# Modulated Mamba block, then two layers of windowed attention and gated FFN

A Trainium2 kernel in raw Bass, and a series of changes to it. Each change is traced through the code, then its result is given.

The kernel first runs a Mamba block over four batches, parks its result in DRAM, and reuses one SBUF arena for two layers of windowed attention and FFN. In the second phase body `I` of a layer projects queries, keys and values of one token-shifted batch in a loop over `st`, then runs scores, softmax and weighting in a loop over `g`, while the FFN of the previous batch `J` is woven into the same steps. PE writes the eight PSUM banks, ACT and DVE empty them, Pool does part of the elementwise work, and SP issues most loads. Each engine runs its own instruction stream, and counted semaphores order every hand-over; several counts carry a fixed offset for buffers that are free at the start.

## The inputs

The reference program's inputs, by name, type and shape:

~~~text
L0_attn_x: float32 [4, 1024, 128]
L0_attn_ln_w: float32 [128]
L0_attn_ln_b: float32 [128]
L0_attn_W_in: float32 [128, 512]
L0_attn_conv_w: float32 [256, 1, 4]
L0_attn_conv_b: float32 [256]
L0_attn_W_xproj: float32 [256, 136]
L0_attn_W_dt: float32 [8, 256]
L0_attn_b_dt: float32 [256]
L0_attn_A_log: float32 [256, 64]
L0_attn_D: float32 [256]
L0_attn_W_out: float32 [256, 128]
L0_ffn_wqkv: float32 [2, 128, 1536]
L0_ffn_q_scale: float32 [2, 64]
L0_ffn_k_scale: float32 [2, 64]
L0_ffn_wo: float32 [2, 512, 128]
L0_ffn_ln_g: float32 [2, 128]
L0_ffn_ln_b: float32 [2, 128]
L0_ffn_w1: float32 [2, 128, 682]
L0_ffn_b1: float32 [2, 682]
L0_ffn_w2: float32 [2, 341, 128]
L0_ffn_b2: float32 [2, 128]
L0_c: float32 [4, 128]
L0_wmod: float32 [128, 768]
~~~

## The kernel

This version passes the check below. Parts that the changes do not touch are left out, as marked.

~~~python
from contextlib import ExitStack
import numpy as np
import concourse.bass as bass
from concourse import mybir
F32 = mybir.dt.float32
BF16 = mybir.dt.bfloat16
ALU = mybir.AluOpType
ACT = mybir.ActivationFunctionType
AX = mybir.AxisListType.X
P = 128
NB = 4
L = 1024
BANK = 512
NC2 = L // BANK
D = 128
HALVES = 2
DI = HALVES * P
NS = 64
TAPS = 4
RANK = D // 16
GRP = 32
NG = 2 * NS // GRP
LAYERS = 2
HEADS = 8
DH = 64
WIN = 64
NW = L // WIN
PAIRS = HEADS // 2
INNER = HEADS * DH
HID = int(D * 4 * 2 / 3)
FB = 3
FROWS = [min(P, HID - P * f) for f in range(FB)]
TOK = L // P
BLOCKS = 2 * PAIRS
STEPS = NC2 * BLOCKS
QUAD = 4
GROUPS = PAIRS * NW // QUAD
CQ = NW // NC2
TILES = BANK // P
LAG = 3
EPS = 1e-5
GELU = "gelu_and_others"
EXP = "exp_and_others"
LOG = "natural_log"
LN2 = float(np.log(2.0))
NORM_SHIFT = 20
LN_SLACK = 2e-7
class Steps:
    def __init__(self, eng, sem):
        self.eng, self.sem, self.base, self.k, self.outer = eng, sem, 0, 0, []
    def done(self, inst):
        inst.then_inc(self.sem, 1)
        self.k += 1
    def wait(self):
        self.eng.wait_ge(self.sem, self.base + self.k)
    def enter(self, var, per):
        self.outer.append((self.base, self.k, per))
        self.base, self.k = self.base + self.k + var * per, 0
    def leave(self, times):
        base, k, per = self.outer.pop()
        assert self.k == per, (self.k, per)
        self.base, self.k = base, k + per * times
LN_AT = {3: ("dev", 0), 5: ("var", 0), 7: ("norm", 0), 8: ("dev", 1), 10: ("var", 1), 12: ("norm", 1)}
FFN_AT = {1: ("ag", 0, 0), 2: ("ag", 0, 1), 3: ("ag", 0, 2), 7: ("w2", 0, 0),
          8: ("ag", 1, 0), 9: ("ag", 1, 1), 10: ("ag", 1, 2), 16: ("w2", 1, 0)}
GELU_AT = {4: 0, 12: 1}
WO_AT = 11
NORM_AT = (8, 10, 11)
INV_AT = (13, 14, 15, 16)
FINAL_AT = {3: (0,), 4: (1, 2), 5: (3,), 6: (4,), 7: (5,), 8: (6,), 9: (7,)}
VECS = {"ln_w": 1, "ln_b": 1, "c": NB, "conv_b": HALVES, "b_dt": HALVES, "D": HALVES, "qk": 4 * LAYERS,
        "ln_g": LAYERS, "ln_b2": LAYERS, "b2": LAYERS, "b1": 2 * FB * LAYERS}
def adaln_block(nc, x, vecs, W_in, conv_w, W_xproj, W_dt, A_log, W_out, wqkv, wo, w1, w2, wmod,
                k_ident, k_centre, k_heads, k_spread, k_select, k_mask, k_tables, out):
    with ExitStack() as ctx:
        def sb(name, shape, dt=F32):
            return ctx.enter_context(nc.sbuf_tensor(name, shape, dt))
        def sem(name):
            return ctx.enter_context(nc.semaphore(name))
        ps = ctx.enter_context(nc.psum_tensor("ps", [P, 8, BANK], F32))
        def banks(first, n=NC2, rows=slice(0, P)):
            return ps[rows, first:first + n, :].rearrange("p a b -> p (a b)")
# ... lines 83 to 104 left out
        ARENA = 44100
        arena = sb("arena", [P, ARENA])
        used = [0]
        def carve(n):
            a = arena[:, used[0]:used[0] + n]
            used[0] += n
            assert used[0] <= ARENA, used[0]
            return a
        def carve3(a, n):
            return carve(a * n).rearrange("p (a n) -> p a n", a=a)
# ... lines 115 to 131 left out
        A = carve3(HALVES, NS)
# ... lines 133 to 139 left out
        BC_BANKS = (4, 6, 2, 0)
        def left(g, rows):
            return hC[g // 2][rows, g % 2, :]
        used[0] = 0
        w_qkv = carve(3 * INNER)
        w_rot = carve(2 * INNER)
        w_o = carve3(PAIRS, D)
        w_1 = carve(2 * HID)
        w_2 = carve3(FB, D)
        heads = carve3(BLOCKS, 3 * GRP)
        unhead = carve(BLOCKS * P // 2).bitcast(BF16).rearrange("p (a n) -> p a n", a=BLOCKS)
        mask = carve(BANK).bitcast(BF16).rearrange("p (a n) -> p a n", a=2)
        tables = carve3(4, L)
        gbuf = carve(FB * BANK)
        hs_all = gbuf[:, 0:WIN + L]
        hs = hs_all[:, WIN:]
        abuf = carve(PAIRS * BANK)
        qraw = [t.rearrange("p (a n) -> p a n", a=PAIRS) for t in (abuf, carve(PAIRS * BANK))]
        qbd = carve(PAIRS * NW * P).rearrange("p (a w n) -> p a w n", a=PAIRS, w=NW)
        kT = carve(PAIRS * (L + WIN)).rearrange("p (a n) -> p a n", a=PAIRS)
        vtok = carve3(NW, INNER)
        oT = carve3(PAIRS, BANK)
        qcos = carve3(2, BANK)
        qsin = carve3(2, BANK)
        qsq = carve3(2, BANK)
# ... lines 165 to 169 left out
        nparts = carve(BANK // 2).bitcast(BF16)
        smax = carve3(2, QUAD)
        ssum = carve3(2, QUAD)
        srec = carve3(2, QUAD)
        xend = qbd.rearrange("p a w n -> p (a w n)")[:, 0:NB * L].rearrange("p (b n) -> p b n", b=NB)
        fs = lnA
        fdev, fsq = lnB[:, 0:BANK], lnB[:, BANK:]
        fin = lnC[:]
        x1_dram = nc.dram_tensor("x1_parked", (P, NB, L), F32, kind="Internal").ap()
        names = """consts_in mod_in mamba_in select_in silu_c mod_ps mod_sb consts_ok prep_ok a_ok
            x_in ln_dev ln_sq ln_var_ps ln_eps ln_rstd ln_bc ln_kept hres_ok xn_ok xc_ps z_ps u_ok zs_ok
            dtr_ps dtr_ok bc_ps bc_hi bc_r1 bc_mid bc_ok dt_ps sp_abs sp_x sp_y sp_ok du_ok
            b_ps dbu_ok c_ps c_ok da_ok h_ok hc_ok y_acc gated mix_ps x1_ok batch_ok
            ident16_ok attn_in wo_in ffn_in weights_ok hs_ok v_ps v_ok qk_ps sq_ok ss_ps halves_ok raw_ok
            norm_log norm_exp norm_min norm_hi norm_rest norm_mid norm_ok inv_ps qk_ok
            sim_ps max_ok shifted exp_ok sum_ok rsum_ok prob_ok pt_ps pt_ok o_ps o_ok wo_ps attn_ok fs_ok
            f_dev f_sq f_kept f_var f_eps f_rstd f_bc f_norm f_in ag_ps av_ok g_ok gelu_ok ff_ok w2_ps f_out
            parked x1_back end_ok stored
            vec_step act_step pool_step marks""".split()
        s = {n: sem(n) for n in names}
        mod_loads = [(vec_s[:], vecs), (wmod_s, wmod), (centre[:], k_centre), (ident[:], k_ident)]
        mamba_loads = [(w_in, W_in),
                       (convw, conv_w.rearrange("d o k -> o (d k)").broadcast_to([P, DI * TAPS])),
# ... lines 193 to 197 left out
        def attn_loads(l):
            return [(w_qkv, wqkv[l]), (tables, k_tables)]
        def ffn_loads(l):
            full = (FB - 1) * P
            return [(w_1, w1[l]),
                    (w_2[:, 0:FB - 1, :], w2[l, 0:full].rearrange("(a p) n -> p a n", p=P)),
                    (w_2[0:FROWS[-1], FB - 1, :], w2[l, full:HID])]
        N_ATTN, N_FFN = len(attn_loads(0)), len(ffn_loads(0))
        def passed(eng):
            eng.sem_inc(s["marks"], 1)
        def table(act, name):
            passed(act)
            act.preload_act_table_set(name)
        block = ctx.enter_context(nc.Block())
        N_LN_MAMBA = 3
        N_FIRST = 2
        @block.sync
        def _(sp):
            for dst, src in mod_loads:
                sp.dma_start(dst, src).then_inc(s["mod_in"], 16)
            for b in range(NB):
                sp.dma_start(xT[:, b, :], x[:, b, :]).then_inc(s["x_in"], 16)
            for dst, src in mamba_loads:
                sp.dma_start(dst, src).then_inc(s["mamba_in"], 16)
            for b in range(NB):
                sp.wait_ge(s["x1_ok"], NC2 * (b + 1))
                sp.dma_start(x1_dram[:, b, :], xT[:, b, :]).then_inc(s["parked"], 16)
            sp.wait_ge(s["batch_ok"], NC2 * NB + 1)
            sp.wait_ge(s["parked"], 16 * NB)
            for dst, src in phase_loads:
                sp.dma_start(dst, src).then_inc(s["consts_in"], 16)
            for l in range(LAYERS):
                if l:
                    sp.wait_ge(s["ss_ps"], STEPS * NB * l + 2)
                    sp.wait_ge(s["halves_ok"], STEPS * NB * l + 2)
                    sp.wait_ge(s["v_ps"], NW * NB * l)
                for dst, src in attn_loads(l):
                    sp.dma_start(dst, src).then_inc(s["attn_in"], 16)
                if l:
                    sp.wait_ge(s["wo_ps"], NC2 * NB * l)
                sp.dma_start(w_o, wo[l].rearrange("(a p) n -> p a n", p=P)).then_inc(s["wo_in"], 16)
                if l:
                    sp.wait_ge(s["w2_ps"], NC2 * NB * l)
                for dst, src in ffn_loads(l):
                    sp.dma_start(dst, src).then_inc(s["ffn_in"], 16)
            sp.wait_ge(s["attn_ok"], NC2 * LAYERS * NB)
            sp.dma_start(xend, x1_dram).then_inc(s["x1_back"], 16)
            for b in range(NB):
                sp.wait_ge(s["end_ok"], b + 1)
                sp.dma_start(out[:, b, :], xend[:, b, :]).then_inc(s["stored"], 16)
            sp.wait_ge(s["stored"], 16 * NB)
        @block.tensor
        def _(pe):
            def variances(bank, squares, t0):
                for t in range(TILES):
                    mm = pe.matmul(ps[:, bank, t:t + 1], squares[:, t0 + t * P:t0 + (t + 1) * P], mean_col[:],
                                   start=True, stop=True)
                return mm
            def on_all_rows(bank, ch):
                for t in range(TILES):
                    mm = pe.matmul(ps[:, bank, t * P:(t + 1) * P], rstd[:, ch, t:t + 1].broadcast_to([P, P]),
                                   ident[:], start=True, stop=True)
                return mm
            def deviations(src, ready, n):
                for ch in range(NC2):
                    pe.wait_ge(s[ready], n + (ch if ready != "x_in" else 0))
                    pe.matmul(ps[:, 4 + ch, :], centre[:], src(ch), start=True, stop=True)\
                        .then_inc(s["ln_dev"], 1)
            def ln_variances(q):
                for ch in range(NC2):
                    pe.wait_ge(s["ln_sq"], NC2 * q + ch + 1)
                    variances(6 + ch, lnB, ch * BANK).then_inc(s["ln_var_ps"], 1)
            def ln_roots(q):
                for ch in range(NC2):
                    pe.wait_ge(s["ln_rstd"], NC2 * q + ch + 1)
                    on_all_rows(6 + ch, ch).then_inc(s["ln_bc"], 1)
            def chunk(ap, ch):
                return ap[:, ch * BANK:(ch + 1) * BANK]
# ... lines 276 to 299 left out
                def z_proj(m):
                    for ch in range(NC2):
                        o = ch * BANK + TAPS - 1
                        mm = pe.matmul(ps[:, 4 + 2 * m + ch, :], w_in[:, DI + m * P:DI + (m + 1) * P],
                                       xn[:, o:o + BANK], start=True, stop=True)
                    mm.then_inc(s["z_ps"], 1)
# ... lines 306 to 321 left out
                def dt_proj(m, first):
                    for ch in range(NC2):
                        mm = pe.matmul(ps[:, first + ch, :], w_dt[0:RANK, m * P:(m + 1) * P],
                                       chunk(dtr, ch), start=True, stop=True)
                    mm.then_inc(s["dt_ps"], 1)
# ... lines 327 to 342 left out
            def states(b, q, norms):
# ... lines 344 to 349 left out
                def spread_b(n, par, G):
                    pe.wait_ge(s["dbu_ok"], G + 1)
                    for ch in range(NC2):
                        mm = pe.matmul(ps[:, 4 + ch, :], select[0:3 * GRP, n, :],
                                       bcs[0:3 * GRP, par, ch * BANK:(ch + 1) * BANK], start=True, stop=True)
                    mm.then_inc(s["b_ps"], 1)
                def spread_c(n, par, G):
                    pe.wait_ge(s["c_ok"], G + 1)
                    for ch in range(NC2):
                        mm = pe.matmul(ps[:, 6 + ch, :], select[0:3 * GRP, n, :],
                                       bcs[0:3 * GRP, 2 + par, ch * BANK:(ch + 1) * BANK], start=True, stop=True)
                    mm.then_inc(s["c_ps"], 1)
# ... lines 362 to 371 left out
                with pe.Fori(1, GRP - 1) as i:
                    G = b * NS + 2 * i + 1
# ... lines 374 to 381 left out
                G = b * NS + NS - 1
                spread_c(GRP - 1, 1, G)
                halves = [(k, m) for k in range(LAG + 1) for m in range(HALVES)]
                def last_sums(first, end):
                    for k, m in halves[first:end]:
                        sum_half((NS - 1 - LAG + k) % 2, G - LAG + k, m)
# ... lines 388 to 425 left out
            ln_roots(q)
            def project(I, st):
                ch, j = st // BLOCKS, st % BLOCKS
                col = (j % 2) * INNER + (j // 2) * P
                pe.wait_ge(s["halves_ok"], STEPS * I + st + 1)
                pe.matmul(ps[:, st % 2, :], w_qkv[:, col:col + P], chunk(hs, ch), start=True, stop=True)
                pe.matmul(ps[:, 2 + st % 2, :], w_rot[:, col:col + P], chunk(hs, ch),
                          start=True, stop=True).then_inc(s["qk_ps"], 1)
            def values(I, t):
                pe.wait_ge(s["v_ok"], NW * I + t + 1)
                pe.matmul(ps[:, 6 + t % 2, :], hs_all[:, t * WIN:t * WIN + P], w_qkv[:, 2 * INNER:],
                          start=True, stop=True).then_inc(s["v_ps"], 1)
            def norms(I, st):
                ch, j = st // BLOCKS, st % BLOCKS
                if j == 0 and ch:
                    pe.wait_ge(s["norm_log"], NC2 * I + ch)
                pe.wait_ge(s["sq_ok"], STEPS * I + st + 3)
                pe.matmul(ps[0:3 * GRP, 4, :], heads[:, j, :], qsq[:, st % 2, :],
                          start=(j == 0), stop=(j == BLOCKS - 1)).then_inc(s["ss_ps"], 1)
            def inverse(I, f):
                ch, j = f // BLOCKS, f % BLOCKS
                pe.wait_ge(s["norm_ok"], NC2 * I + ch + 1)
                pe.wait_ge(s["qk_ok"], STEPS * I + f + 1)
                pe.matmul(ps[:, 5, :], unhead[0:3 * GRP, j, :], nparts[0:3 * GRP, :],
                          start=True, stop=True).then_inc(s["inv_ps"], 1)
            def scores(I, g):
                quad, hp = g // PAIRS, g % PAIRS
                ch = quad * QUAD // CQ
                pe.wait_ge(s["shifted"], GROUPS * I + g + 1)
                pe.wait_ge(s["qk_ok"], STEPS * I + ch * BLOCKS + 2 * hp + 3)
                pe.matmul(ps[:, g % 2, :], ident16[:], mask[:, min(quad, 1), :], start=True, stop=False,
                          skip_group_check=True)
                for i in range(QUAD):
                    w = quad * QUAD + i
                    mm = pe.matmul(ps[:, g % 2, i * P:(i + 1) * P], qbd[:, hp, w, :],
                                   kT[:, hp, w * WIN:(w + 2) * WIN], start=False, stop=True,
                                   skip_group_check=True)
                mm.then_inc(s["sim_ps"], 1)
            def turn(I, g):
                n = GROUPS * I + g
                pe.wait_ge(s["prob_ok"], n + 3)
                pe.wait_ge(s["pt_ok"], n + 1)
                for i in range(QUAD):
                    mm = pe.transpose(ps[:, 2 + g % 2, i * P:(i + 1) * P], pr[:, g % 2, i * P:(i + 1) * P],
                                      ident[:])
                mm.then_inc(s["pt_ps"], 1)
            def weigh(I, g):
                quad, hp = g // PAIRS, g % PAIRS
                n = GROUPS * I + g
                pe.wait_ge(s["pt_ok"], n + 3)
                pe.wait_ge(s["o_ok"], n + 1)
                for i in range(QUAD):
                    mm = pe.matmul(ps[:, 4, i * P:(i + 1) * P], vtok[:, quad * QUAD + i, hp * P:(hp + 1) * P],
                                   pT[:, g % 2, i * P:(i + 1) * P], start=True, stop=True)
                mm.then_inc(s["o_ps"], 1)
            def out_proj(l, I, ch, bank):
                pe.wait_ge(s["wo_in"], 16 * (l + 1))
                pe.wait_ge(s["o_ok"], GROUPS * I + (ch + 1) * GROUPS // NC2 + 1)
                for hp in range(PAIRS):
                    mm = pe.matmul(ps[:, bank, :], w_o[:, hp, :], oT[:, hp, :],
                                   start=(hp == 0), stop=(hp == PAIRS - 1))
                mm.then_inc(s["wo_ps"], 1)
            def ffn_norm(J, step):
                if step not in LN_AT:
                    return
                what, ch = LN_AT[step]
                K = NC2 * J + ch
                if what == "dev":
                    pe.wait_ge(s["fs_ok"], J + 1)
                    if ch:
                        pe.wait_ge(s["f_in"], K)
                    pe.matmul(ps[:, 5, :], centre[:], chunk(fs, ch), start=True, stop=True).then_inc(s["f_dev"], 1)
                if what == "var":
                    pe.wait_ge(s["f_kept"], K + 1)
                    variances(5, fsq, 0).then_inc(s["f_var"], 1)
                if what == "norm":
                    pe.wait_ge(s["f_rstd"], K + 1)
                    on_all_rows(5, ch).then_inc(s["f_bc"], 1)
            def ffn_piece(l, J, step):
# ... lines 505 to 507 left out
                K = NC2 * J + ch
                if what == "ag":
                    rows, o = FROWS[f], f * P
                    pe.wait_ge(s["ffn_in"], 16 * N_FFN * (l + 1))
                    pe.wait_ge(s["f_in"], K + 1)
                    if f:
                        pe.wait_ge(s["av_ok"], FB * K + f)
# ... lines 515 to 526 left out
            def body(l, I, lj, J):
                pe.wait_ge(s["hs_ok"], I + 1)
                pe.wait_ge(s["pt_ok"], GROUPS * I + 2)
                for st in range(STEPS + 1):
                    if st < STEPS:
                        project(I, st)
                    if st == 1 and J is not None:
                        pe.wait_ge(s["attn_ok"], NC2 * J + 1)
                        out_proj(lj, J, 1, 5)
                    if st in INV_AT:
                        if st == min(INV_AT) and J is not None:
                            pe.wait_ge(s["f_in"], NC2 * (J + 1))
                        inverse(I, 2 * (st - min(INV_AT)))
                    if st < NW:
                        values(I, st)
                    if st in INV_AT:
                        inverse(I, 2 * (st - min(INV_AT)) + 1)
                    if st >= 1:
                        norms(I, st - 1)
                    if J is not None:
                        ffn_norm(J, st)
                pe.wait_ge(s["v_ok"], NW * (I + 1) + 2)
                scores(I, 0)
                for g in range(GROUPS + 3):
                    for j in FINAL_AT.get(g, ())[:1]:
                        inverse(I, BLOCKS + j)
                    if g + 1 < GROUPS:
                        scores(I, g + 1)
                    if g == WO_AT:
                        pe.wait_ge(s["qk_ok"], STEPS * (I + 1) + 1)
                        out_proj(l, I, 0, 5)
                    if 2 <= g < GROUPS + 2:
# ... lines 559 to 565 left out
            pe.wait_ge(s["select_in"], 48)
            pe.wait_ge(s["ident16_ok"], 1)
            for l in range(LAYERS):
                pe.wait_ge(s["weights_ok"], 6 * (l + 1))
                first = l * NB
                body(l, first, l - 1, first - 1 if l else None)
# ... lines 572 to 574 left out
            J = LAYERS * NB - 1
# ... lines 576 to 582 left out
        def _(act):
            own = Steps(act, s["act_step"])
            def ln_squares(q):
                for ch in range(NC2):
                    act.wait_ge(s["ln_dev"], NC2 * q + ch + 1)
                    act.activation(lnB[:, ch * BANK:(ch + 1) * BANK], ps[:, 4 + ch, :], ACT.Square)\
                        .then_inc(s["ln_sq"], 1)
            def ln_eps(q):
                for ch in range(NC2):
                    act.wait_ge(s["ln_var_ps"], NC2 * q + ch + 1)
                    act.activation(ln_var[:, ch, :], ps[:, 6 + ch, 0:TILES], ACT.Identity, bias=epsv[:, 0:1])\
                        .then_inc(s["ln_eps"], 1)
# ... lines 595 to 604 left out
            def prepare(b, norm):
# ... lines 606 to 621 left out
                def first_part(g):
                    act.wait_ge(s["bc_ps"], NG * b + g + 1)
                    act.copy(bcs[0:3 * GRP, g, :], banks(BC_BANKS[g], rows=slice(0, 3 * GRP))).then_inc(s["bc_hi"], 1)
                def second_part(g):
                    rows = slice(0, 2 * GRP)
                    act.wait_ge(s["bc_r1"], NG * b + g + 1)
                    act.copy(bcs[rows, g, :], left(g, rows)).then_inc(s["bc_mid"], 1)
                first_part(0)
                first_part(1)
# ... lines 631 to 639 left out
            def states(b):
                def state(n, par, G):
# ... lines 642 to 646 left out
                    act.wait_ge(s["hc_ok"], HALVES * (G + 1))
                    act.copy(Csb[par], banks(6)).then_inc(s["c_ok"], 1)
                act.wait_ge(s["sp_ok"], b + 1)
                table(act, EXP)
# ... lines 651 to 667 left out
            states(NB - 1)
            ln_squares(N_LN_MAMBA * NB - 1)
            ln_eps(N_LN_MAMBA * NB - 1)
            def squares(I, st):
                n = STEPS * I + st
                act.wait_ge(s["qk_ps"], n + 1)
                act.wait_ge(s["ss_ps"], n + 1)
                act.activation(qsq[:, st % 2, :], ps[:, st % 2, :], ACT.Square).then_inc(s["sq_ok"], 1)
            def value_copy(I, t):
                act.wait_ge(s["v_ps"], NW * I + t + 1)
                act.copy(vtok[:, t, :], ps[:, 6 + t % 2, :]).then_inc(s["v_ok"], 1)
            def norm_piece(I, ch, k):
                K = NC2 * I + ch
                rows = slice(0, 3 * GRP)
                if k == 0:
                    act.wait_ge(s["ss_ps"], STEPS * I + BLOCKS * (ch + 1) + 2)
                    if ch:
                        act.wait_ge(s["norm_ok"], K)
                    table(act, LOG)
                    act.activation(nlog[rows, :], ps[rows, 4, :], ACT.Ln, scale=float(2 ** NORM_SHIFT),
                                   bias=epsv[rows, 2:3]).then_inc(s["norm_log"], 1)
                    table(act, EXP)
                    act.wait_ge(s["norm_log"], K + 1)
                    act.activation(ninv[rows, :], nlog[rows, :], ACT.Exp, scale=-0.5,
                                   bias=epsv[rows, 3:4]).then_inc(s["norm_exp"], 1)
                if k == 1:
                    act.wait_ge(s["norm_min"], K + 1)
                    if ch:
                        act.wait_ge(s["inv_ps"], STEPS * I + BLOCKS)
                    act.copy(nparts[rows, :], ninv[rows, :]).then_inc(s["norm_hi"], 1)
                if k == 2:
                    act.wait_ge(s["norm_rest"], K + 1)
                    rows = slice(0, 2 * GRP)
                    act.copy(nparts[rows, :], nrest[rows, :]).then_inc(s["norm_mid"], 1)
            def exps(I, g):
                n = GROUPS * I + g
                act.wait_ge(s["shifted"], n + 3)
                act.wait_ge(s["prob_ok"], n + 1)
                act.activation(ex[:, g % 2, :], sc[:, g % 2, :], ACT.Exp).then_inc(s["exp_ok"], 1)
            def turned(I, g):
                n = GROUPS * I + g
                act.wait_ge(s["pt_ps"], n + 3)
                act.wait_ge(s["o_ps"], n + 1)
                act.copy(pT[:, g % 2, :], ps[:, 2 + g % 2, :]).then_inc(s["pt_ok"], 1)
            def heads_out(I, g):
                quad, hp = g // PAIRS, g % PAIRS
# ... lines 714 to 722 left out
            def ffn_norm(J, step):
                if step not in LN_AT:
                    return
                what, ch = LN_AT[step]
                K = NC2 * J + ch
                if what == "dev":
                    act.wait_ge(s["f_dev"], K + 1)
                    act.activation(fsq, ps[:, 5, :], ACT.Square).then_inc(s["f_sq"], 1)
                if what == "var":
                    act.wait_ge(s["f_var"], K + 1)
                    act.activation(ln_var[:, ch, :], ps[:, 5, 0:TILES], ACT.Identity, bias=epsv[:, 0:1])\
                        .then_inc(s["f_eps"], 1)
            def ffn_piece(l, J, step):
                if step in FFN_AT:
                    what, ch, f = FFN_AT[step]
                    K = NC2 * J + ch
# ... lines 739 to 746 left out
                if step in GELU_AT:
                    K = NC2 * J + GELU_AT[step]
                    act.wait_ge(s["g_ok"], FB * K + FB)
                    table(act, GELU)
                    act.activation(gbuf, gbuf, ACT.Gelu).then_inc(s["gelu_ok"], 1)
                    table(act, EXP)
            def body(I, lj, J):
                act.wait_ge(s["o_ps"], GROUPS * I + 2)
                for st in range(STEPS + 1):
                    if st < STEPS:
                        squares(I, st)
                    if st < NW:
                        value_copy(I, st)
                    if st in NORM_AT:
                        norm_piece(I, 0, NORM_AT.index(st))
                    if st == STEPS:
                        norm_piece(I, 1, 0)
                    if J is not None:
                        ffn_norm(J, st)
                for g in range(GROUPS + 3):
                    if g < GROUPS:
# ... lines 768 to 790 left out
        def _(dve):
            own = Steps(dve, s["vec_step"])
            def ln_keep(q):
                for ch in range(NC2):
                    dve.wait_ge(s["ln_sq"], NC2 * q + ch + 1)
                    dve.tensor_copy(lnA[:, ch * BANK:(ch + 1) * BANK], ps[:, 4 + ch, :]).then_inc(s["ln_kept"], 1)
# ... lines 797 to 845 left out
            def hres_end(b, q):
                ln_end(hf[:, b, :], mod[:, 1, bass.ds(b, 1)], mod[:, 0, bass.ds(b, 1)], q, "hres_ok")
            def xn_end(q):
                ln_end(xn[:, TAPS - 1:], at["ln_w"], at["ln_b"], q, "xn_ok")
            def prepare(b, norm):
# ... lines 851 to 860 left out
                def rest(g):
                    rows = slice(0, 2 * GRP)
                    dve.wait_ge(s["bc_hi"], NG * b + g + 1)
                    dve.tensor_tensor(left(g, rows), banks(BC_BANKS[g], rows=rows), bcs[rows, g, :], ALU.subtract)\
                        .then_inc(s["bc_r1"], 1)
# ... lines 866 to 875 left out
                def softplus_end(m):
# ... lines 877 to 882 left out
                    own.wait()
                    dve.tensor_tensor(du[:, m, :], d, u[:, m, :], ALU.mult).then_inc(s["du_ok"], 1)
                series(0)
                rest(0)
# ... lines 887 to 892 left out
            def states(b):
                dve.wait_ge(s["du_ok"], HALVES * (b + 1))
                def inject(par, G):
                    dve.wait_ge(s["b_ps"], G + 1)
                    dve.wait_ge(s["h_ok"], G + 1)
                    bb2 = banks(4).unsqueeze(1).broadcast_to([P, HALVES, L])
                    dve.tensor_tensor(dBu[par], du, bb2, ALU.mult).then_inc(s["dbu_ok"], 1)
                def scan(par, G):
                    dve.wait_ge(s["dbu_ok"], G + 2)
# ... lines 902 to 907 left out
                with dve.Fori(0, GRP - 1) as i:
                    G = b * NS + 2 * i
# ... lines 910 to 913 left out
                G = b * NS + NS - 2
# ... lines 915 to 917 left out
            def finish(b, q, norms):
# ... lines 919 to 924 left out
                for ch in range(NC2):
                    z = zs[:, :, ch * BANK:(ch + 1) * BANK]
                    dve.tensor_tensor(z, y[:, :, ch, :], z, ALU.mult).then_inc(s["gated"], 1)
                if norms:
                    xn_end(q + 1)
                for ch in range(NC2):
# ... lines 931 to 934 left out
                    dve.scalar_tensor_tensor(xT[:, b, cols], lnA[:, cols], gate[:, 0, bass.ds(b, 1)],
                                             xT[:, b, cols], ALU.mult, ALU.add).then_inc(s["x1_ok"], 1)
            ln_keep(0)
            hres_end(0, 0)
# ... lines 939 to 941 left out
            OWN_PREPARE, OWN_FINISH = 6 * HALVES, (N_FIRST + 1) * NC2
# ... lines 943 to 954 left out
            ln_end(hf[:, NB - 1, :], mod[:, 4, NB - 1:NB], mod[:, 3, NB - 1:NB], q, "batch_ok")
            for name in ("halves_ok", "shifted"):
                dve.sem_inc(s[name], 2)
            for name in ("qk_ok", "f_out"):
                dve.sem_inc(s[name], 1)
            dve.wait_ge(s["batch_ok"], NC2 * NB + 1)
            dve.wait_ge(s["parked"], 16 * NB)
            dve.tensor_copy(ident16[:], ident[:]).then_inc(s["ident16_ok"], 1)
            dve.memset(kT[:, :, 0:WIN], 0.0)
            dve.memset(qbd, 0.0)
            dve.memset(gbuf, 0.0)
            def shift_to(dst, b):
                dve.tensor_copy(dst[0:DH, :], hf[0:DH, b, :])
                return dve.tensor_copy(dst[DH:P, 1:L], hf[DH:P, b, 0:L - 1])
            def halves(I, st):
                ch, j = st // BLOCKS, st % BLOCKS
                n = STEPS * I + st
                t = 2 * (j % 2)
                cols = slice(ch * BANK, (ch + 1) * BANK)
                dve.wait_ge(s["sq_ok"], n + 3)
                dve.wait_ge(s["raw_ok"], n + 1)
                dve.tensor_tensor(qcos[:, st % 2, :], ps[:, st % 2, :], tables[:, t, cols], ALU.mult)
                dve.tensor_tensor(qsin[:, st % 2, :], ps[:, 2 + st % 2, :], tables[:, t + 1, cols], ALU.mult)\
                    .then_inc(s["halves_ok"], 1)
            def norm_piece(I, ch, k):
                K = NC2 * I + ch
                rows = slice(0, 3 * GRP)
                if k == 0:
                    dve.wait_ge(s["norm_exp"], K + 1)
                    dve.tensor_scalar(ninv[rows, :], ninv[rows, :], 1e12, None, ALU.min).then_inc(s["norm_min"], 1)
                if k == 1:
                    dve.wait_ge(s["norm_hi"], K + 1)
                    dve.tensor_tensor(nrest[rows, :], ninv[rows, :], nparts[rows, :], ALU.subtract)\
                        .then_inc(s["norm_rest"], 1)
                if k == 2:
                    dve.wait_ge(s["norm_mid"], K + 1)
                    third = slice(GRP, 2 * GRP)
                    dve.tensor_tensor(nparts[third, :], nrest[third, :], nparts[third, :], ALU.subtract)\
                        .then_inc(s["norm_ok"], 1)
            def scaled(I, f):
                ch, j = f // BLOCKS, f % BLOCKS
                hp, n = j // 2, STEPS * I + f
                dve.wait_ge(s["inv_ps"], n + 1)
                dve.wait_ge(s["raw_ok"], n + 3)
                if j % 2:
                    kk = kT[:, hp, WIN + ch * BANK:WIN + (ch + 1) * BANK]
                    dve.tensor_tensor(kk, kk, ps[:, 5, :], ALU.mult).then_inc(s["qk_ok"], 1)
                else:
                    for h in range(2):
                        rows = slice(h * DH, (h + 1) * DH)
                        win = "p (w i) -> p w i"
                        tt = dve.tensor_tensor(qbd[rows, hp, ch * CQ:(ch + 1) * CQ, h * WIN:(h + 1) * WIN],
                                               qraw[ch][rows, hp, :].rearrange(win, i=WIN),
                                               ps[rows, 5, :].rearrange(win, i=WIN), ALU.mult)
                    tt.then_inc(s["qk_ok"], 1)
            def row_max(I, g):
                dve.wait_ge(s["sim_ps"], GROUPS * I + g + 1)
                dve.tensor_reduce(smax[:, g % 2, :], ps[:, g % 2, :].rearrange("p (w j) -> p w j", j=P),
                                  AX, ALU.max).then_inc(s["max_ok"], 1)
            def shift_in(I, g):
                n = GROUPS * I + g
                dve.wait_ge(s["max_ok"], n + 1)
                dve.wait_ge(s["exp_ok"], n + 1)
# ... lines 1018 to 1021 left out
            def row_sum(I, g):
                dve.wait_ge(s["exp_ok"], GROUPS * I + g + 3)
                dve.tensor_reduce(ssum[:, g % 2, :], ex[:, g % 2, :].rearrange("p (w j) -> p w j", j=P),
                                  AX, ALU.add).then_inc(s["sum_ok"], 1)
            def row_rec(I, g):
                n = GROUPS * I + g
                dve.wait_ge(s["sum_ok"], n + 1)
                dve.wait_ge(s["prob_ok"], n + 1)
                dve.reciprocal(srec[:, g % 2, :], ssum[:, g % 2, :]).then_inc(s["rsum_ok"], 1)
            def attn_add(I, b, ch, bank):
                cols = slice(ch * BANK, (ch + 1) * BANK)
                dve.wait_ge(s["wo_ps"], NC2 * I + ch + 1)
                dve.tensor_tensor(hf[:, b, cols], hf[:, b, cols], ps[:, bank, :], ALU.add).then_inc(s["attn_ok"], 1)
            def close(J, b):
                attn_add(J, b, 1, 5)
                dve.wait_ge(s["attn_ok"], NC2 * J + 2)
                passed(dve)
                dve.memset(fs[DH:P, 0:1], 0.0)
                shift_to(fs, b).then_inc(s["fs_ok"], 1)
            def ffn_norm(l, J, step):
                if step not in LN_AT:
                    return
                what, ch = LN_AT[step]
                K = NC2 * J + ch
                if what == "dev":
                    dve.wait_ge(s["f_sq"], K + 1)
                    dve.tensor_copy(fdev, ps[:, 5, :]).then_inc(s["f_kept"], 1)
                if what == "norm":
                    dve.wait_ge(s["f_kept"], K + 1)
                    dve.wait_ge(s["f_bc"], K + 1)
                    dve.tensor_tensor(fdev, fdev, ps[:, 5, :], ALU.mult).then_inc(s["f_norm"], 1)
                    dve.wait_ge(s["f_norm"], K + 1)
                    dve.tensor_scalar(fin[:, ch * BANK:(ch + 1) * BANK], fdev, at["ln_g"][:, l:l + 1],
                                      at["ln_b2"][:, l:l + 1], ALU.mult, ALU.add).then_inc(s["f_in"], 1)
            def ffn_piece(l, J, b, step):
                ll = bass.ds(l, 1)
# ... lines 1058 to 1060 left out
                K = NC2 * J + ch
# ... lines 1062 to 1066 left out
                if what == "w2":
                    cols = slice(ch * BANK, (ch + 1) * BANK)
                    dve.wait_ge(s["w2_ps"], K + 1)
                    dve.scalar_tensor_tensor(hf[:, b, cols], ps[:, 6, :], at["b2"][:, ll], hf[:, b, cols],
                                             ALU.add, ALU.add).then_inc(s["f_out"], 1)
            def body(l, b, I, lj, bj, J):
                if l:
                    dve.wait_ge(s["f_out"], NC2 * (I - NB + 1) + 1)
                    passed(dve)
                dve.memset(hs_all[:, 0:WIN], 0.0)
                dve.memset(hs[DH:P, 0:1], 0.0)
                shift_to(hs, b).then_inc(s["hs_ok"], 1)
                dve.wait_ge(s["prob_ok"], GROUPS * I + 2)
                for st in range(STEPS + 1):
                    if st in INV_AT:
                        scaled(I, 2 * (st - min(INV_AT)))
                    if st < STEPS:
                        halves(I, st)
                    if st == 1 and J is not None:
                        close(J, bj)
                    if st - 1 in NORM_AT:
# ... lines 1088 to 1090 left out
                    if J is not None:
                        ffn_norm(lj, J, st)
                dve.wait_ge(s["raw_ok"], STEPS * (I + 1) + 2)
                for g in range(GROUPS + 3):
                    if 1 <= g <= GROUPS:
# ... lines 1096 to 1110 left out
            for l in range(LAYERS):
                first = l * NB
                dve.wait_ge(s["attn_in"], 16 * N_ATTN * (l + 1))
                dve.wait_ge(s["consts_in"], 16 * len(phase_loads))
                for t in range(4):
                    dve.tensor_scalar(tables[:, t, :], tables[:, t, :], qv[:, l, t:t + 1], None, ALU.mult)\
                        .then_inc(s["weights_ok"], 1)
                dve.wait_ge(s["weights_ok"], 6 * (l + 1))
                body(l, 0, first, l - 1, NB - 1, first - 1 if l else None)
                passed(dve)
                with dve.Fori(1, NB) as b:
                    body(l, b, first + b, l, b - 1, first + b - 1)
            J = LAYERS * NB - 1
# ... lines 1124 to 1130 left out
            for b in range(NB):
                dve.scalar_tensor_tensor(xend[:, b, :], hf[:, b, :], gate[:, 1, b:b + 1], xend[:, b, :],
                                         ALU.mult, ALU.add).then_inc(s["end_ok"], 1)
        @block.gpsimd
        def _(pool):
            def inverse_root(ch, var_ready, n, done):
                pool.wait_ge(s[var_ready], n)
                pool.tensor_tensor(rstd[:, ch, :], ln_var[:, ch, :], minus_half[:, 0:1].broadcast_to([P, TILES]),
                                   ALU.pow).then_inc(s[done], 1)
            def layer_norm(q):
                for ch in range(NC2):
                    inverse_root(ch, "ln_eps", NC2 * q + ch + 1, "ln_rstd")
# ... lines 1143 to 1185 left out
            pool.wait_ge(s["parked"], 16 * NB)
            pool.dma_start(unhead[0:3 * GRP], k_spread).then_inc(s["select_in"], 16)
            pool.dma_start(mask, k_mask).then_inc(s["select_in"], 16)
            def raw(I, st):
                ch, j = st // BLOCKS, st % BLOCKS
                hp, n = j // 2, STEPS * I + st
                dst = kT[:, hp, WIN + ch * BANK:WIN + (ch + 1) * BANK] if j % 2 else qraw[ch][:, hp, :]
                pool.wait_ge(s["halves_ok"], n + 3)
                pool.tensor_tensor(dst, qcos[:, st % 2, :], qsin[:, st % 2, :], ALU.add).then_inc(s["raw_ok"], 1)
            def probs(I, g):
                n = GROUPS * I + g
                pool.wait_ge(s["rsum_ok"], n + 1)
                pool.wait_ge(s["pt_ps"], n + 1)
                pool.tensor_tensor(pr[:, g % 2, :].rearrange("p (w j) -> p w j", j=P),
                                   ex[:, g % 2, :].rearrange("p (w j) -> p w j", j=P),
                                   srec[:, g % 2, :].unsqueeze(2).broadcast_to([P, QUAD, P]),
                                   ALU.mult).then_inc(s["prob_ok"], 1)
            def ffn_norm(J, step):
                if step in LN_AT and LN_AT[step][0] == "var":
                    ch = LN_AT[step][1]
                    inverse_root(ch, "f_eps", NC2 * J + ch + 1, "f_rstd")
            def ffn_piece(J, step):
                for at_step, ch in GELU_AT.items():
                    K = NC2 * J + ch
# ... lines 1210 to 1225 left out
            for l in range(LAYERS):
                first = l * NB
                pool.wait_ge(s["attn_in"], 16 * N_ATTN * (l + 1))
                w4 = w_qkv[:, 0:2 * INNER].rearrange("p (h a d) -> p h a d", a=2, d=DH // 2)
                r4 = w_rot.rearrange("p (h a d) -> p h a d", a=2, d=DH // 2)
                for a in range(2):
                    pool.tensor_copy(r4[:, :, a, :], w4[:, :, 1 - a, :]).then_inc(s["weights_ok"], 1)
                body(first, first - 1 if l else None)
                passed(pool)
# ... lines 1235 to 1240 left out
def columns(v):
    return np.ascontiguousarray(v.reshape(-1, P).T)
def packed_vectors(a):
    half = DH // 2
    qk = []
    for l in range(LAYERS):
        for name in ("L0_ffn_q_scale", "L0_ffn_k_scale"):
            v = a[name][l]
            qk += [np.tile(v, 2), np.tile(np.concatenate([v[half:], v[:half]]), 2)]
# ... lines 1250 to 1290 left out
def kernel(**inputs):
# ... lines 1292 to 1300 left out
    args = [nc.dram_tensor("in_" + n, a.shape, mybir.dt.from_np(a.dtype), kind="ExternalInput").ap()
            for n, a in arrays.items()]
    y = nc.dram_tensor("out_y", (D, NB, L), F32, kind="ExternalOutput").ap()
# ... lines 1304 to 1307 left out
~~~

## The check

Each version is built for the chip and then run in the instruction-level simulator with its race detector on. The run must end, and the outputs must be finite and agree with the reference within bounds. A version can fail by a data race (a PSUM bank conflict among them), a semaphore race, a deadlock, NaN or inf, wrong values, a read of memory that it has not written, or a refusal by the build. The simulator fills memory that was never written with NaN and refuses most reads of bytes that still belong to an earlier tile.

## Change 1, to the kernel above

~~~diff
--- before.py
+++ after.py
@@ -151,8 +151,7 @@
         mask = carve(BANK).bitcast(BF16).rearrange("p (a n) -> p a n", a=2)
         tables = carve3(4, L)
         gbuf = carve(FB * BANK)
-        hs_all = gbuf[:, 0:WIN + L]
-        hs = hs_all[:, WIN:]
+        hs = gbuf[:, 0:L]
         abuf = carve(PAIRS * BANK)
         qraw = [t.rearrange("p (a n) -> p a n", a=PAIRS) for t in (abuf, carve(PAIRS * BANK))]
         qbd = carve(PAIRS * NW * P).rearrange("p (a w n) -> p a w n", a=PAIRS, w=NW)
@@ -180,7 +179,7 @@
             x_in ln_dev ln_sq ln_var_ps ln_eps ln_rstd ln_bc ln_kept hres_ok xn_ok xc_ps z_ps u_ok zs_ok
             dtr_ps dtr_ok bc_ps bc_hi bc_r1 bc_mid bc_ok dt_ps sp_abs sp_x sp_y sp_ok du_ok
             b_ps dbu_ok c_ps c_ok da_ok h_ok hc_ok y_acc gated mix_ps x1_ok batch_ok
-            ident16_ok attn_in wo_in ffn_in weights_ok hs_ok v_ps v_ok qk_ps sq_ok ss_ps halves_ok raw_ok
+            ident16_ok attn_in wo_in ffn_in weights_ok hs_ok v_ps v_ok v_moved0 v_moved1 qk_ps sq_ok ss_ps halves_ok raw_ok
             norm_log norm_exp norm_min norm_hi norm_rest norm_mid norm_ok inv_ps qk_ok
             sim_ps max_ok shifted exp_ok sum_ok rsum_ok prob_ok pt_ps pt_ok o_ps o_ok wo_ps attn_ok fs_ok
             f_dev f_sq f_kept f_var f_eps f_rstd f_bc f_norm f_in ag_ps av_ok g_ok gelu_ok ff_ok w2_ps f_out
@@ -226,20 +225,31 @@
             sp.wait_ge(s["parked"], 16 * NB)
             for dst, src in phase_loads:
                 sp.dma_start(dst, src).then_inc(s["consts_in"], 16)
+            def move_values(I):
+                for half in range(2):
+                    sp.wait_ge(s["v_ok"], TOK * I + (half + 1) * TOK // 2 + 2)
+                    w, end = half * CQ, (half + 1) * CQ
+                    skip = 2 * (w == 0)
+                    sp.dma_start(vtok[0:WIN, w + skip:end:2, :], vtok[WIN:P, w + skip - 1:end - 1:2, :])\
+                        .then_inc(s[f"v_moved{half}"], 16)
+                    sp.dma_start(vtok[WIN:P, w:end:2, :], vtok[0:WIN, w + 1:end:2, :]).then_inc(s[f"v_moved{half}"], 16)
             for l in range(LAYERS):
                 if l:
                     sp.wait_ge(s["ss_ps"], STEPS * NB * l + 2)
                     sp.wait_ge(s["halves_ok"], STEPS * NB * l + 2)
-                    sp.wait_ge(s["v_ps"], NW * NB * l)
+                    sp.wait_ge(s["v_ps"], TOK * NB * l)
                 for dst, src in attn_loads(l):
                     sp.dma_start(dst, src).then_inc(s["attn_in"], 16)
                 if l:
                     sp.wait_ge(s["wo_ps"], NC2 * NB * l)
                 sp.dma_start(w_o, wo[l].rearrange("(a p) n -> p a n", p=P)).then_inc(s["wo_in"], 16)
+                move_values(l * NB)
                 if l:
                     sp.wait_ge(s["w2_ps"], NC2 * NB * l)
                 for dst, src in ffn_loads(l):
                     sp.dma_start(dst, src).then_inc(s["ffn_in"], 16)
+                for b in range(1, NB):
+                    move_values(l * NB + b)
             sp.wait_ge(s["attn_ok"], NC2 * LAYERS * NB)
             sp.dma_start(xend, x1_dram).then_inc(s["x1_back"], 16)
             for b in range(NB):
@@ -432,8 +442,8 @@
                 pe.matmul(ps[:, 2 + st % 2, :], w_rot[:, col:col + P], chunk(hs, ch),
                           start=True, stop=True).then_inc(s["qk_ps"], 1)
             def values(I, t):
-                pe.wait_ge(s["v_ok"], NW * I + t + 1)
-                pe.matmul(ps[:, 6 + t % 2, :], hs_all[:, t * WIN:t * WIN + P], w_qkv[:, 2 * INNER:],
+                pe.wait_ge(s["v_ok"], TOK * I + t + 1)
+                pe.matmul(ps[:, 6 + t % 2, :], hs[:, t * P:(t + 1) * P], w_qkv[:, 2 * INNER:],
                           start=True, stop=True).then_inc(s["v_ps"], 1)
             def norms(I, st):
                 ch, j = st // BLOCKS, st % BLOCKS
@@ -473,6 +483,7 @@
                 quad, hp = g // PAIRS, g % PAIRS
                 n = GROUPS * I + g
                 pe.wait_ge(s["pt_ok"], n + 3)
+                pe.wait_ge(s[f"v_moved{quad * QUAD // CQ}"], 32 * (I + 1))
                 pe.wait_ge(s["o_ok"], n + 1)
                 for i in range(QUAD):
                     mm = pe.matmul(ps[:, 4, i * P:(i + 1) * P], vtok[:, quad * QUAD + i, hp * P:(hp + 1) * P],
@@ -537,7 +548,7 @@
                         if st == min(INV_AT) and J is not None:
                             pe.wait_ge(s["f_in"], NC2 * (J + 1))
                         inverse(I, 2 * (st - min(INV_AT)))
-                    if st < NW:
+                    if st < TOK:
                         values(I, st)
                     if st in INV_AT:
                         inverse(I, 2 * (st - min(INV_AT)) + 1)
@@ -545,7 +556,7 @@
                         norms(I, st - 1)
                     if J is not None:
                         ffn_norm(J, st)
-                pe.wait_ge(s["v_ok"], NW * (I + 1) + 2)
+                pe.wait_ge(s["v_ok"], TOK * (I + 1) + 2)
                 scores(I, 0)
                 for g in range(GROUPS + 3):
                     for j in FINAL_AT.get(g, ())[:1]:
@@ -674,8 +685,8 @@
                 act.wait_ge(s["ss_ps"], n + 1)
                 act.activation(qsq[:, st % 2, :], ps[:, st % 2, :], ACT.Square).then_inc(s["sq_ok"], 1)
             def value_copy(I, t):
-                act.wait_ge(s["v_ps"], NW * I + t + 1)
-                act.copy(vtok[:, t, :], ps[:, 6 + t % 2, :]).then_inc(s["v_ok"], 1)
+                act.wait_ge(s["v_ps"], TOK * I + t + 1)
+                act.copy(vtok[:, 2 * t + 1, :], ps[:, 6 + t % 2, :]).then_inc(s["v_ok"], 1)
             def norm_piece(I, ch, k):
                 K = NC2 * I + ch
                 rows = slice(0, 3 * GRP)
@@ -755,7 +766,7 @@
                 for st in range(STEPS + 1):
                     if st < STEPS:
                         squares(I, st)
-                    if st < NW:
+                    if st < TOK:
                         value_copy(I, st)
                     if st in NORM_AT:
                         norm_piece(I, 0, NORM_AT.index(st))
@@ -961,6 +972,7 @@
             dve.wait_ge(s["parked"], 16 * NB)
             dve.tensor_copy(ident16[:], ident[:]).then_inc(s["ident16_ok"], 1)
             dve.memset(kT[:, :, 0:WIN], 0.0)
+            dve.memset(vtok[0:WIN, 0, :], 0.0)
             dve.memset(qbd, 0.0)
             dve.memset(gbuf, 0.0)
             def shift_to(dst, b):
@@ -1073,8 +1085,7 @@
                 if l:
                     dve.wait_ge(s["f_out"], NC2 * (I - NB + 1) + 1)
                     passed(dve)
-                dve.memset(hs_all[:, 0:WIN], 0.0)
-                dve.memset(hs[DH:P, 0:1], 0.0)
+                    dve.memset(hs[DH:P, 0:1], 0.0)
                 shift_to(hs, b).then_inc(s["hs_ok"], 1)
                 dve.wait_ge(s["prob_ok"], GROUPS * I + 2)
                 for st in range(STEPS + 1):
~~~

The change projects values per 128-token tile into the odd slots of `vtok`, fills the even slots by DMA in `move_values`, moves `hs` to the start of `gbuf`, and puts the `hs[DH:P, 0:1]` memset under `if l:`. Two things are to be checked: whether `hs[DH:P, 0:1]` is zero at every `shift_to`, and whether every `vtok` slot is complete under `v_moved0` and `v_moved1` before `weigh` reads it.

`shift_to` writes `dst[0:DH, :]` and `dst[DH:P, 1:L]`, so `hs[DH:P, 0:1]` is zero only through a memset. `hs` is `gbuf[:, 0:L]`, which makes that cell column 0 of `gbuf`, rows 64 to 127. `if l:` is decided at build, so layer 0 relies on the single `dve.memset(gbuf, 0.0)`. Body 0 has `J` None, and body 1 shifts before its own FFN work. In body 1 `J` is 0: ACT waits on `g_ok` for the three hidden blocks, and `act.activation(gbuf, gbuf, ACT.Gelu)` leaves hidden values in all 1536 columns. Bodies 2 and 3 shift around that cell and find an FFN value where zero belongs.

`move_values` waits for 4, then 8 copies past the offset of 2. Half 0 fills slots 0 to 6 from 1 to 7, half 1 fills 8 to 14 from 7 to 15, and slot 0's first 64 rows keep their memset. Each half adds 32 per batch, and `weigh` waits for `32 * (I + 1)`, so every slot is complete.

The slots carry the wrong token 0 of batches 2 and 3, as do their queries and keys, and attention spreads it to neighbouring tokens: wrong values.

Verdict: it gives wrong values.

Result: the version gave wrong values.

~~~text
output 0 (4, 1024, 128): relative error 1.380e-01 (under 2e-2 is asked for); farthest at (3, 5, 2): 110.35480499267578 for -7.625263214111328
~~~

## Change 2, to the kernel above

~~~diff
--- before.py
+++ after.py
@@ -151,8 +151,7 @@
         mask = carve(BANK).bitcast(BF16).rearrange("p (a n) -> p a n", a=2)
         tables = carve3(4, L)
         gbuf = carve(FB * BANK)
-        hs_all = gbuf[:, 0:WIN + L]
-        hs = hs_all[:, WIN:]
+        hs = gbuf[:, 0:L]
         abuf = carve(PAIRS * BANK)
         qraw = [t.rearrange("p (a n) -> p a n", a=PAIRS) for t in (abuf, carve(PAIRS * BANK))]
         qbd = carve(PAIRS * NW * P).rearrange("p (a w n) -> p a w n", a=PAIRS, w=NW)
@@ -180,7 +179,7 @@
             x_in ln_dev ln_sq ln_var_ps ln_eps ln_rstd ln_bc ln_kept hres_ok xn_ok xc_ps z_ps u_ok zs_ok
             dtr_ps dtr_ok bc_ps bc_hi bc_r1 bc_mid bc_ok dt_ps sp_abs sp_x sp_y sp_ok du_ok
             b_ps dbu_ok c_ps c_ok da_ok h_ok hc_ok y_acc gated mix_ps x1_ok batch_ok
-            ident16_ok attn_in wo_in ffn_in weights_ok hs_ok v_ps v_ok qk_ps sq_ok ss_ps halves_ok raw_ok
+            ident16_ok attn_in wo_in ffn_in weights_ok hs_ok v_ps v_ok v_moved0 v_moved1 qk_ps sq_ok ss_ps halves_ok raw_ok
             norm_log norm_exp norm_min norm_hi norm_rest norm_mid norm_ok inv_ps qk_ok
             sim_ps max_ok shifted exp_ok sum_ok rsum_ok prob_ok pt_ps pt_ok o_ps o_ok wo_ps attn_ok fs_ok
             f_dev f_sq f_kept f_var f_eps f_rstd f_bc f_norm f_in ag_ps av_ok g_ok gelu_ok ff_ok w2_ps f_out
@@ -226,20 +225,31 @@
             sp.wait_ge(s["parked"], 16 * NB)
             for dst, src in phase_loads:
                 sp.dma_start(dst, src).then_inc(s["consts_in"], 16)
+            def move_values(I):
+                for half in range(2):
+                    sp.wait_ge(s["v_ok"], TOK * I + (half + 1) * TOK // 2 + 2)
+                    w, end = half * CQ, (half + 1) * CQ
+                    skip = 2 * (w == 0)
+                    sp.dma_start(vtok[0:WIN, w + skip:end:2, :], vtok[WIN:P, w + skip - 1:end - 1:2, :])\
+                        .then_inc(s[f"v_moved{half}"], 16)
+                    sp.dma_start(vtok[WIN:P, w:end:2, :], vtok[0:WIN, w + 1:end:2, :]).then_inc(s[f"v_moved{half}"], 16)
             for l in range(LAYERS):
                 if l:
                     sp.wait_ge(s["ss_ps"], STEPS * NB * l + 2)
                     sp.wait_ge(s["halves_ok"], STEPS * NB * l + 2)
-                    sp.wait_ge(s["v_ps"], NW * NB * l)
+                    sp.wait_ge(s["v_ps"], TOK * NB * l)
                 for dst, src in attn_loads(l):
                     sp.dma_start(dst, src).then_inc(s["attn_in"], 16)
                 if l:
                     sp.wait_ge(s["wo_ps"], NC2 * NB * l)
                 sp.dma_start(w_o, wo[l].rearrange("(a p) n -> p a n", p=P)).then_inc(s["wo_in"], 16)
+                move_values(l * NB)
                 if l:
                     sp.wait_ge(s["w2_ps"], NC2 * NB * l)
                 for dst, src in ffn_loads(l):
                     sp.dma_start(dst, src).then_inc(s["ffn_in"], 16)
+                for b in range(1, NB):
+                    move_values(l * NB + b)
             sp.wait_ge(s["attn_ok"], NC2 * LAYERS * NB)
             sp.dma_start(xend, x1_dram).then_inc(s["x1_back"], 16)
             for b in range(NB):
@@ -432,8 +442,8 @@
                 pe.matmul(ps[:, 2 + st % 2, :], w_rot[:, col:col + P], chunk(hs, ch),
                           start=True, stop=True).then_inc(s["qk_ps"], 1)
             def values(I, t):
-                pe.wait_ge(s["v_ok"], NW * I + t + 1)
-                pe.matmul(ps[:, 6 + t % 2, :], hs_all[:, t * WIN:t * WIN + P], w_qkv[:, 2 * INNER:],
+                pe.wait_ge(s["v_ok"], TOK * I + t + 1)
+                pe.matmul(ps[:, 6 + t % 2, :], hs[:, t * P:(t + 1) * P], w_qkv[:, 2 * INNER:],
                           start=True, stop=True).then_inc(s["v_ps"], 1)
             def norms(I, st):
                 ch, j = st // BLOCKS, st % BLOCKS
@@ -473,6 +483,7 @@
                 quad, hp = g // PAIRS, g % PAIRS
                 n = GROUPS * I + g
                 pe.wait_ge(s["pt_ok"], n + 3)
+                pe.wait_ge(s[f"v_moved{quad * QUAD // CQ}"], 32 * (I + 1))
                 pe.wait_ge(s["o_ok"], n + 1)
                 for i in range(QUAD):
                     mm = pe.matmul(ps[:, 4, i * P:(i + 1) * P], vtok[:, quad * QUAD + i, hp * P:(hp + 1) * P],
@@ -537,7 +548,7 @@
                         if st == min(INV_AT) and J is not None:
                             pe.wait_ge(s["f_in"], NC2 * (J + 1))
                         inverse(I, 2 * (st - min(INV_AT)))
-                    if st < NW:
+                    if st < TOK:
                         values(I, st)
                     if st in INV_AT:
                         inverse(I, 2 * (st - min(INV_AT)) + 1)
@@ -545,7 +556,7 @@
                         norms(I, st - 1)
                     if J is not None:
                         ffn_norm(J, st)
-                pe.wait_ge(s["v_ok"], NW * (I + 1) + 2)
+                pe.wait_ge(s["v_ok"], TOK * (I + 1) + 2)
                 scores(I, 0)
                 for g in range(GROUPS + 3):
                     for j in FINAL_AT.get(g, ())[:1]:
@@ -674,8 +685,8 @@
                 act.wait_ge(s["ss_ps"], n + 1)
                 act.activation(qsq[:, st % 2, :], ps[:, st % 2, :], ACT.Square).then_inc(s["sq_ok"], 1)
             def value_copy(I, t):
-                act.wait_ge(s["v_ps"], NW * I + t + 1)
-                act.copy(vtok[:, t, :], ps[:, 6 + t % 2, :]).then_inc(s["v_ok"], 1)
+                act.wait_ge(s["v_ps"], TOK * I + t + 1)
+                act.copy(vtok[:, 2 * t + 1, :], ps[:, 6 + t % 2, :]).then_inc(s["v_ok"], 1)
             def norm_piece(I, ch, k):
                 K = NC2 * I + ch
                 rows = slice(0, 3 * GRP)
@@ -755,7 +766,7 @@
                 for st in range(STEPS + 1):
                     if st < STEPS:
                         squares(I, st)
-                    if st < NW:
+                    if st < TOK:
                         value_copy(I, st)
                     if st in NORM_AT:
                         norm_piece(I, 0, NORM_AT.index(st))
@@ -961,6 +972,7 @@
             dve.wait_ge(s["parked"], 16 * NB)
             dve.tensor_copy(ident16[:], ident[:]).then_inc(s["ident16_ok"], 1)
             dve.memset(kT[:, :, 0:WIN], 0.0)
+            dve.memset(vtok[0:WIN, 0, :], 0.0)
             dve.memset(qbd, 0.0)
             dve.memset(gbuf, 0.0)
             def shift_to(dst, b):
@@ -1073,7 +1085,6 @@
                 if l:
                     dve.wait_ge(s["f_out"], NC2 * (I - NB + 1) + 1)
                     passed(dve)
-                dve.memset(hs_all[:, 0:WIN], 0.0)
                 dve.memset(hs[DH:P, 0:1], 0.0)
                 shift_to(hs, b).then_inc(s["hs_ok"], 1)
                 dve.wait_ge(s["prob_ok"], GROUPS * I + 2)
~~~

The change projects values once per 128-token tile into the odd slots of `vtok`, lets `move_values` fill the even slots by DMA between partition halves, and starts `hs` at column 0 of `gbuf`. Two things are to be checked: whether the waits on `v_ok`, `v_moved0`, `v_moved1` and `o_ps` order every `vtok` write against its readers, and whether `move_values` sits among SP's waits without a circular wait.

`value_copy` of tile t writes slot 2t + 1 and increments `v_ok`, whose waits carry an offset of 2. `move_values` waits for 4 copies before half 0, which reads slots 1 to 7, and for 8 before half 1, which reads 7 to 15. Each half's two DMAs add 32, and `weigh` waits for `32 * (I + 1)`; the Trainium skill's page "DMA: Bandwidth & Descriptors" says only the full count means landed data. Slot 0's first 64 rows stay zero from the memset. In reverse, `weigh` has waited on both halves, and ACT opens the next body at `GROUPS * I + 2` on `o_ps`, so new copies, and the moves behind them, follow every reader.

In layer 1 SP waits for 8 on `wo_ps`, runs `move_values(4)`, then waits for 8 on `w2_ps`. The eighth `wo_ps` comes at `st == 1` of body 4, ahead of its `weigh`. The eighth `w2_ps` belongs to `J` = 3 in body 4, whose `weigh` needs those moves, already issued. `move_values(0)` needs only body 0's values, while FFN weights serve `J` = 0 in body 1. No circle exists.

Verdict: it passes the check.

Result: the version passed the check.

## Change 3, on top of change 2

~~~diff
--- before.py
+++ after.py
@@ -60,6 +60,8 @@
         base, k, per = self.outer.pop()
         assert self.k == per, (self.k, per)
         self.base, self.k = base, k + per * times
+def inv_bank(f):
+    return 5 if f >= BLOCKS else 6 + f % 2
 LN_AT = {3: ("dev", 0), 5: ("var", 0), 7: ("norm", 0), 8: ("dev", 1), 10: ("var", 1), 12: ("norm", 1)}
 FFN_AT = {1: ("ag", 0, 0), 2: ("ag", 0, 1), 3: ("ag", 0, 2), 7: ("w2", 0, 0),
           8: ("ag", 1, 0), 9: ("ag", 1, 1), 10: ("ag", 1, 2), 16: ("w2", 1, 0)}
@@ -545,8 +547,6 @@
                         pe.wait_ge(s["attn_ok"], NC2 * J + 1)
                         out_proj(lj, J, 1, 5)
                     if st in INV_AT:
-                        if st == min(INV_AT) and J is not None:
-                            pe.wait_ge(s["f_in"], NC2 * (J + 1))
                         inverse(I, 2 * (st - min(INV_AT)))
                     if st < TOK:
                         values(I, st)
@@ -556,7 +556,9 @@
                         norms(I, st - 1)
                     if J is not None:
                         ffn_norm(J, st)
-                pe.wait_ge(s["v_ok"], TOK * (I + 1) + 2)
+                pe.wait_ge(s["qk_ok"], STEPS * I + BLOCKS + 1)
+                if J is not None:
+                    pe.wait_ge(s["f_in"], NC2 * (J + 1))
                 scores(I, 0)
                 for g in range(GROUPS + 3):
                     for j in FINAL_AT.get(g, ())[:1]:
@@ -1010,14 +1012,14 @@
                 dve.wait_ge(s["raw_ok"], n + 3)
                 if j % 2:
                     kk = kT[:, hp, WIN + ch * BANK:WIN + (ch + 1) * BANK]
-                    dve.tensor_tensor(kk, kk, ps[:, 5, :], ALU.mult).then_inc(s["qk_ok"], 1)
+                    dve.tensor_tensor(kk, kk, ps[:, inv_bank(f), :], ALU.mult).then_inc(s["qk_ok"], 1)
                 else:
                     for h in range(2):
                         rows = slice(h * DH, (h + 1) * DH)
                         win = "p (w i) -> p w i"
                         tt = dve.tensor_tensor(qbd[rows, hp, ch * CQ:(ch + 1) * CQ, h * WIN:(h + 1) * WIN],
                                                qraw[ch][rows, hp, :].rearrange(win, i=WIN),
-                                               ps[rows, 5, :].rearrange(win, i=WIN), ALU.mult)
+                                               ps[rows, inv_bank(f), :].rearrange(win, i=WIN), ALU.mult)
                     tt.then_inc(s["qk_ok"], 1)
             def row_max(I, g):
                 dve.wait_ge(s["sim_ps"], GROUPS * I + g + 1)
~~~

The change makes `scaled` take its PSUM bank from `inv_bank`, moves PE's `f_in` wait from the first `inverse` to just before `scores`, and replaces the `v_ok` wait there by one on `qk_ok`. Two things are to be checked: whether the bank `scaled` reads is the one `inverse` wrote for that `f`, and whether `ffn_norm` is done with bank 5 before `inverse` writes it.

`inverse` still writes `ps[:, 5, :]` for every f. `scaled` now reads `inv_bank(f)`, which is bank 6 or 7 for f below 8, where `values` left its last tiles. First-chunk queries and keys are therefore multiplied by value projections. That is a fault from body 0 on, but only the comparison after the run can see it.

At step 12 of a body with `J`, PE spreads the roots into bank 5 and increments `f_bc`; DVE's `ffn_norm` then runs `dve.tensor_tensor(fdev, fdev, ps[:, 5, :], ALU.mult)`, and `f_in` follows it. PE's `inverse(I, 0)` at step 13 overwrites bank 5 and waits only on `norm_ok` and `qk_ok`. The `norm_ok` subtraction belongs under `if st - 1 in NORM_AT:`, with last step 12, ahead of `ffn_norm(lj, J, st)` in DVE's order. `qk_ok` at `STEPS * I + 1` needs only the previous batch's `scaled`, given its starting 1.

Both waits can pass while that multiply still reads bank 5. The `f_in` wait now stands only before `scores`, after these matmuls. PE's write races DVE's read in the first body that has a `J`, before any output is compared.

Verdict: it fails with a data race.

Result: the version failed with a data race.

~~~text
PsumBankConflict: PSUM bank conflict (core 0): PE WRITE(ps) and the earlier DVE READ(ps) both use PSUM bank 5, partitions 0-31, and nothing orders them: the earlier instruction is DVE instruction #905 and engine PE is only synchronized with DVE instructions through #904. Two engines may not access one 2048-byte PSUM bank within the same 32-partition quadrant at the same time, reads included and whether or not their bytes overlap (here partitions 0-127 on DVE and 0-127 on PE): the bank is one single-ported RAM per partition and the hardware does not arbitrate. On trn2 the NEFF runs to completion and NRT reports TRAINIUM_NC_ERROR_TYPE_PSUM_COLLISION (NRT_EXEC_COMPLETED_WITH_ERR, code 1004), a colliding read can return corrupted data and a colliding Activation or DVE write is mostly dropped; measured for every pairing of a PE write, an Activation read or write and a DVE read or write in one block, clean across quadrants and across banks. Order the two with a semaphore wait, or put them on different banks. (neuron-cc's scheduler fences such pairs, in a pass concourse does not run; Tile serializes the accesses to each PSUM bank.)
[cut]
~~~

## Change 4, on top of change 2

~~~diff
--- before.py
+++ after.py
@@ -60,6 +60,8 @@
         base, k, per = self.outer.pop()
         assert self.k == per, (self.k, per)
         self.base, self.k = base, k + per * times
+def inv_bank(f):
+    return 5 if f >= BLOCKS else 6 + f % 2
 LN_AT = {3: ("dev", 0), 5: ("var", 0), 7: ("norm", 0), 8: ("dev", 1), 10: ("var", 1), 12: ("norm", 1)}
 FFN_AT = {1: ("ag", 0, 0), 2: ("ag", 0, 1), 3: ("ag", 0, 2), 7: ("w2", 0, 0),
           8: ("ag", 1, 0), 9: ("ag", 1, 1), 10: ("ag", 1, 2), 16: ("w2", 1, 0)}
@@ -455,8 +457,13 @@
             def inverse(I, f):
                 ch, j = f // BLOCKS, f % BLOCKS
                 pe.wait_ge(s["norm_ok"], NC2 * I + ch + 1)
-                pe.wait_ge(s["qk_ok"], STEPS * I + f + 1)
-                pe.matmul(ps[:, 5, :], unhead[0:3 * GRP, j, :], nparts[0:3 * GRP, :],
+                if ch:
+                    pe.wait_ge(s["qk_ok"], STEPS * I + f + 1)
+                elif j > 1:
+                    pe.wait_ge(s["qk_ok"], STEPS * I + f)
+                else:
+                    pe.wait_ge(s["v_ok"], TOK * (I + 1) + 2)
+                pe.matmul(ps[:, inv_bank(f), :], unhead[0:3 * GRP, j, :], nparts[0:3 * GRP, :],
                           start=True, stop=True).then_inc(s["inv_ps"], 1)
             def scores(I, g):
                 quad, hp = g // PAIRS, g % PAIRS
@@ -556,7 +563,9 @@
                         norms(I, st - 1)
                     if J is not None:
                         ffn_norm(J, st)
-                pe.wait_ge(s["v_ok"], TOK * (I + 1) + 2)
+                pe.wait_ge(s["qk_ok"], STEPS * I + BLOCKS + 1)
+                if J is not None:
+                    pe.wait_ge(s["f_in"], NC2 * (J + 1))
                 scores(I, 0)
                 for g in range(GROUPS + 3):
                     for j in FINAL_AT.get(g, ())[:1]:
@@ -1010,14 +1019,14 @@
                 dve.wait_ge(s["raw_ok"], n + 3)
                 if j % 2:
                     kk = kT[:, hp, WIN + ch * BANK:WIN + (ch + 1) * BANK]
-                    dve.tensor_tensor(kk, kk, ps[:, 5, :], ALU.mult).then_inc(s["qk_ok"], 1)
+                    dve.tensor_tensor(kk, kk, ps[:, inv_bank(f), :], ALU.mult).then_inc(s["qk_ok"], 1)
                 else:
                     for h in range(2):
                         rows = slice(h * DH, (h + 1) * DH)
                         win = "p (w i) -> p w i"
                         tt = dve.tensor_tensor(qbd[rows, hp, ch * CQ:(ch + 1) * CQ, h * WIN:(h + 1) * WIN],
                                                qraw[ch][rows, hp, :].rearrange(win, i=WIN),
-                                               ps[rows, 5, :].rearrange(win, i=WIN), ALU.mult)
+                                               ps[rows, inv_bank(f), :].rearrange(win, i=WIN), ALU.mult)
                     tt.then_inc(s["qk_ok"], 1)
             def row_max(I, g):
                 dve.wait_ge(s["sim_ps"], GROUPS * I + g + 1)
~~~

The change puts the first-chunk `inverse` results alternately in banks 6 and 7 through `inv_bank`, loosens their `qk_ok` waits, and replaces the `v_ok` wait before `scores` by waits on `qk_ok` and `f_in`. Two things are to be checked: whether `value_copy` or `scaled` has finished with bank 6 or 7 before each `inverse` overwrites it, and whether the waits before `scores` free banks 5, 6 and 7 for their next writers.

`value_copy` reads banks 6 and 7, and `inverse` for f 0 and 1 waits on `v_ok` for `TOK * (I + 1) + 2`, which is all eight copies past the offset of 2. ACT has left both banks by then. For f 2 to 7 the wait is `STEPS * I + f` on `qk_ok`. DVE starts that semaphore at 1, so f - 1 of this batch's multiplications are done, through `scaled` f - 2, the last reader of bank 6 + f % 2. `scaled` uses the same `inv_bank(f)` behind its `inv_ps` wait.

Before `scores`, `STEPS * I + BLOCKS + 1` on `qk_ok` means `scaled` 0 to 7 are done, so banks 6 and 7 have no reader when PE goes on. `f_in` at `NC2 * (J + 1)` is awaited there, and the wait at `st == min(INV_AT)` stays too; it follows both of DVE's multiplies by bank 5. The `FINAL_AT` inverses, f 8 to 15, then take bank 5, each waiting for `STEPS * I + f + 1`, hence for `scaled` f - 1. `out_proj` at `WO_AT` waits for all sixteen. Every overwrite follows its reader.

Verdict: it passes the check.

Result: the version passed the check.

## Change 5, on top of change 2

~~~diff
--- before.py
+++ after.py
@@ -151,7 +151,8 @@
         mask = carve(BANK).bitcast(BF16).rearrange("p (a n) -> p a n", a=2)
         tables = carve3(4, L)
         gbuf = carve(FB * BANK)
-        hs = gbuf[:, 0:L]
+        hs_all = gbuf[:, 0:WIN + L]
+        hs = hs_all[:, WIN:]
         abuf = carve(PAIRS * BANK)
         qraw = [t.rearrange("p (a n) -> p a n", a=PAIRS) for t in (abuf, carve(PAIRS * BANK))]
         qbd = carve(PAIRS * NW * P).rearrange("p (a w n) -> p a w n", a=PAIRS, w=NW)
~~~

The change defines `hs_all` again over the first `WIN + L` columns of `gbuf` and makes `hs` its part from column `WIN` on, leaving every use of `hs` as it was. Two things are to be checked: whether every column of `hs` that `project` and `values` read is freshly written or zeroed at the new offset, and whether `hs` data left in `gbuf` stays out of the FFN's result.

`hs` is now columns 64 to 1087 of `gbuf`. `shift_to` writes rows 0 to 63 of all 1024 columns of `hs` and rows 64 to 127 of columns 1 to 1023; `dve.memset(hs[DH:P, 0:1], 0.0)` runs in every body and covers the remaining cell, at column 64 of `gbuf`. `project` reads `chunk(hs, ch)` and `values` reads `hs[:, t * P:(t + 1) * P]` for t 0 to 7, all inside `hs`, after PE's wait on `hs_ok`. Nothing reads columns 0 to 63 as `hs`, so every column used is fresh.

The hidden layer has 341 channels in three blocks of 512 columns, with `FROWS` 128, 128 and 85. Gelu waits for `FB * K + FB` on `g_ok`, so all three blocks have their hidden values first. Only rows 85 to 127 of columns 1024 to 1087 still hold `hs` data or its GELU, which is finite. They lie outside the 341 channels: `w_2[0:FROWS[-1], FB - 1, :]` loads weights for 85 rows. DVE also waits on `w2_ps` for `K + 1` before its next `shift_to`, so the FFN has finished reading `gbuf`.

Verdict: it passes the check.

Result: the version passed the check.
